# A change to a kernel

A Trainium2 kernel in raw Bass. Each change is traced through the code before it is run; then its result is given, and at the end why.

## The inputs

From the reference program:

~~~python
kernel_name = 'mk_adaln_attn_ffn_d1_seqx_r4_30e63d'
~~~

The reference program's inputs, by name, type and shape:

~~~text
x: float32 [64, 64, 256]
cond_8: float32 [64, 8]
L0_cond_W_base: float32 [256, 256]
L0_cond_b_base: float32 [256]
L0_cond_As: float32 [8, 16, 256]
L0_cond_Bs: float32 [8, 256, 16]
L0_attn_q_w: float32 [256, 256]
L0_attn_k_w: float32 [256, 256]
L0_attn_v_w: float32 [256, 256]
L0_attn_o_w: float32 [256, 256]
L0_attn_cs_w1: float32 [64, 256]
L0_attn_cs_b1: float32 [64]
L0_attn_cs_w2: float32 [16, 64]
L0_attn_cs_b2: float32 [16]
L0_attn_decay_params: float32 [16, 16]
L0_cond2_weight: float32 [8, 256, 256]
L0_cond2_mask: float32 [256, 256]
L0_cond2_bias: float32 [256]
L0_ffn_ln1_g: float32 [256]
L0_ffn_ln1_b: float32 [256]
L0_ffn_ln2_g: float32 [256]
L0_ffn_ln2_b: float32 [256]
L0_ffn_Wq: float32 [256, 256]
L0_ffn_Wk: float32 [256, 256]
L0_ffn_Wv: float32 [256, 256]
L0_ffn_Wo: float32 [256, 256]
L0_ffn_Wg: float32 [256, 8]
L0_ffn_W1: float32 [8, 256, 1024]
L0_ffn_b1: float32 [8, 1024]
L0_ffn_W2: float32 [8, 1024, 256]
L0_ffn_b2: float32 [8, 256]
~~~

## The kernel

This version passes the check below. Parts that the changes do not touch are left out, as marked.

~~~python
import concourse.bass as bass
from concourse import mybir
from contextlib import ExitStack
F32 = mybir.dt.float32
F16 = mybir.dt.float16
BF16 = mybir.dt.bfloat16
U32 = mybir.dt.uint32
I32 = mybir.dt.int32
ALU = mybir.AluOpType
ACT = mybir.ActivationFunctionType
AX_X = mybir.AxisListType.X
P = 128
B, T, D = 64, 64, 256
H, DH = 16, 16
E, R = 8, 16
F = 1024
CH = D // P
FC = F // P
GB = 4
GT = GB * T
NG = B // GB
NT = GT // P
# ... lines 23 to 34 stand in the diff
WE = 2 * D * F // P
W2_AT = WE // 2
W_SCALE = 256.0
DC = 64
# ... lines 39 to 43 left out
def bass_adaln_attn_ffn(nc, x_t, cond_t, w_base, b_base, lora_a, lora_b, wq, wk, wv, wo, cs_w1, cs_b1, cs_w2,
                        cs_b2, decay, c2_w, c2_mask, c2_bias, ln1_g, ln1_b, ln2_g, ln2_b, fq, fk, fv, fo, fg,
                        fw, fb1, fb2, ident_in, pad_ids, out):
    with ExitStack() as ctx:
        def sb(name, shape, dt=F32):
            return ctx.enter_context(nc.sbuf_tensor(name, shape, dt))
# ... lines 50 to 56 stand in the diff
        def carve(shape, dt=F32):
            n = 1
            for k in shape[1:]:
                n *= k
            words = n * (2 if dt in (F16, BF16) else 4) // 4
            a = arena[:, taken[0]:taken[0] + words]
            taken[0] += words
            assert taken[0] <= E * WE
            if dt != F32:
                a = a.bitcast(dt)
            names = "abcdefg"[:len(shape) - 1]
            if len(names) > 1:
                a = a.rearrange(f"p ({' '.join(names)}) -> p {' '.join(names)}", **dict(zip(names[1:], shape[2:])))
            return a
        xs = nc.dram_tensor("rows_by_expert", [NROWS, ROW // 2], I32, kind="Internal").ap()
        w_split = nc.dram_tensor("w_split", [P, E * 2, 2, W2_AT], F16, kind="Internal").ap()
        w_base_s = carve([P, CH, D])
# ... lines 74 to 84 stand in the diff
        cond_all = sb("cond_all", [P, E, B])
        b_base_s = sb("b_base_s", [P, CH])
        cs_b1_s = sb("cs_b1_s", [DC, 1])
        cs_b2_s = sb("cs_b2_s", [P, CH])
# ... lines 89 to 104 left out
        xt = carve([P, CH, GT])
        lora_h = carve([P, GT])
        y0t = carve([P, CH, GT])
        cs_h = carve([P, GT])
        lc = carve([P, CH * GT])
        lam = carve([P, CH * GT])
        lam_first = carve([P, CH * GT])
        cum = carve([P, CH * GT])
        cum_mid = carve([P, CH * GB])
        cum_inv = carve([P, CH * GT])
        v_decay = carve([P, GB, NR * CH, PW])
        k_decay = carve([P, CH, GB, 2, T])
# ... lines 117 to 124 stand in the diff
        q_block = carve([P, CH, GB, NR, T])
        q_pair = carve([P, CH, GB, 2, T], BF16)
# ... lines 127 to 135 stand in the diff
        mv = sb("mv", [P, NT, 2])
        var_e = sb("var_e", [P, NT])
        rstd = sb("rstd", [P, NT])
        row_max = sb("row_max", [P, GB, CH * NR])
# ... lines 140 to 143 left out
        top_i = sb("top_i", [P, NT, 8], U32)
        top_f = sb("top_f", [P, NT, 8])
        ex = sb("ex", [P, NT, E])
        ex_sum = sb("ex_sum", [P, NT])
        two_sum = sb("two_sum", [P, NT])
        pick = sb("pick", [P, NT, 2, E])
# ... lines 150 to 156 stand in the diff
        ones = sb("ones", [P, P])
        picked = sb("picked", [P, NT, E])
        rank = sb("rank", [P, NT, E])
        tot = sb("tot", [P, NT, E])
        before = sb("before", [P, NT + 1, E])
        region0 = sb("region0", [P, E])
        slot = sb("slot", [P, K, NT, E])
        pos_f = sb("pos_f", [P, K, NT])
# ... lines 165 to 179 stand in the diff
        past_n = sb("past_n", [P, NJT, E])
        tile_e = sb("tile_e", [P, NJT])
        tile_first = sb("tile_first", [P, NJT])
        tile_row = sb("tile_row", [P, NJT])
        tile_e_i = sb("tile_e_i", [P, NJT], I32)
        tile_row_i = sb("tile_row_i", [P, NJT], I32)
        ones8 = sb("ones8", [P, E])
        b1_all = sb("b1_all", [P, E, FC])
        b2_f = probs[0:1, :, :, :, :].rearrange("p b c r t -> p (b c r t)")[:, 0:E * D].rearrange("p (e d) -> p e d", e=E)
# ... lines 189 to 199 stand in the diff
                 "xg_made xg_used x1_ready x1_kept z_ready z_kept var_made rstd_made hn_made ht_ready ht_kept "
                 "qb_ready qb_kept kb_ready kb_kept vb_ready vb_kept smax_ready max_kept shift_made st_ready p_kept "
                 "pv_ready ctx_kept ctxt_ready ctxt_kept wo_ready z2_kept acc_made mt_ready mt_kept gate_ready lg_made "
                 "logits_kept ex_made stage_in split_made split_out m_made rows_made ranks_ready ranks_kept pos_made scattered acc_out "
                 "pads_out tables_made zero_rows t_ready xt_kept h_ready h_kept hid_split hi_made "
                 "ye_ready ye_kept added ").split()
        names += [f"srows_in{k}" for k in range(UNROLL)] + [f"w_in{e}" for e in range(E)]
        s = {n: sem(n) for n in names}
        CONSTS = 21
        DECAY_STEPS = 8
# ... lines 210 to 216 stand in the diff
            (w_base_s, w_base), (lora_a_s, lora_a), (lora_b_s, lora_b), (wq_s, wq), (wk_s, wk), (wv_s, wv),
            (wo_s, wo), (fq_s, fq), (fk_s, fk), (fv_s, fv), (fo_s, fo), (cs_w1_s, cs_w1), (cs_w2_s, cs_w2),
            (fg_s, fg), (c2_w_s, c2_w), (c2_mask_s, c2_mask), (cs_b1_s, cs_b1), (cs_b2_s, cs_b2),
            (decay_s, decay), (b_base_s, b_base), (ident, ident_in), (b1_all, fb1), (b2_f, fb2)]
        @block.sync
        def _(sp):
            for n in names:
                if n not in software:
                    sp.sem_inc(s[n], START)
            for dst, src in loads:
                sp.dma_start(dst[:], src).then_inc(s["weights_in"], 16)
            for j, src in enumerate((ln1_g, ln1_b)):
                sp.dma_start(lng[:, j, :], src).then_inc(s["weights_in"], 16)
            sp.dma_start(c2_bias_s[:], c2_bias.partition_broadcast(P)).then_inc(s["weights_in"], 16)
            sp.dma_start(cond_all[:], cond_t.partition_broadcast(P)).then_inc(s["weights_in"], 16)
            for e in range(E):
                sp.dma_start(cond_er[e * R:(e + 1) * R, :], cond_t[e, :].partition_broadcast(R)).then_inc(s["weights_in"], 16)
            for j in range(2):
                sp.dma_start(ln2_rows[:, j, :], (ln2_g, ln2_b)[j].partition_broadcast(P)).then_inc(s["weights_in"], 16)
            sp.wait_ge(s["consts_made"], START + CONSTS)
            sp.dma_start(out[NTOK:NTOK + P, :], zeros[:, :]).then_inc(s["zero_rows"], 16)
            sp.dma_start(pad_row[:, ID_AT:ID_AT + 2].bitcast(I32), pad_ids).then_inc(s["zero_rows"], 16)
            sp.dma_start(xt[:, :, :], x_t[:, :, 0:GT]).then_inc(s["xt_in"], 16)
            def weights_in(i):
                sp.wait_ge(s["split_made"], START + i)
                sp.dma_start(stage[:, :], fw[:, bass.ds(i, 1), :].rearrange("p e w -> p (e w)")).then_inc(s["stage_in"], 16)
            def halves_out(i):
                sp.wait_ge(s["split_made"], START + i + 1)
                sp.dma_start(w_split[:, bass.ds(i, 1), :, :].rearrange("p e s w -> p (e s) w"),
                             halves[:, :, :]).then_inc(s["split_out"], 16)
            def x_in(i):
                sp.wait_ge(s["x1t_kept"], START + i)
                sp.dma_start(xt[:, :, :], x_t[:, :, bass.ds(i * GT, GT)]).then_inc(s["xt_in"], 16)
            weights_in(0)
            x_in(1)
            with sp.Fori(2, NG) as i:
# ... lines 253 to 288 stand in the diff
            nc.gpsimd.memset(par_mask[:], 1.0).then_inc(s["consts_made"], 1)
            nc.gpsimd.memset(causal[:], 1.0).then_inc(s["consts_made"], 1)
            nc.gpsimd.memset(same_head[:], 1.0).then_inc(s["consts_made"], 1)
# ... lines 292 to 295 left out
            nc.gpsimd.memset(pad_row[:], 0.0).then_inc(s["consts_made"], 1)
            nc.gpsimd.memset(ones_h[:], 1.0).then_inc(s["consts_made"], 1)
# ... lines 298 to 306 left out
            pool.wait_ge(s["consts_made"], START + 18)
            nc.gpsimd.affine_select(out=lower[:, :], in_=lower[:, :], compare_op=ALU.is_gt, fill=0.0,
                                    base=0, pattern=[[1, P]], channel_multiplier=-1).then_inc(s["consts_made"], 1)
            pool.wait_ge(s["consts_made"], START + 19)
            for half in range(2):
                rows_ = slice(half * T, half * T + T)
                nc.gpsimd.affine_select(out=causal[rows_, :], in_=causal[rows_, :], compare_op=ALU.is_ge, fill=0.0,
                                        base=0, pattern=[[1, T]], channel_multiplier=-1).then_inc(s["consts_made"], 1)
                pool.wait_ge(s["consts_made"], START + 20 + half)
            pool.wait_ge(s["consts_made"], START + CONSTS)
            pool.wait_ge(s["mask_done"], START + 6)
            G = nc.gpsimd
            def then(ins, name, i, k):
                ins.then_inc(s[name], 1)
                pool.wait_ge(s[name], i * 2 + (START + k))
            def tick(n):
                pool.wait_ge(s["ticks"], START + n)
                G.tensor_tensor(pool_tick[:, 0:1], pool_tick[:, 1:2], pool_tick[:, 1:2], ALU.mult).then_inc(s["ticks"], 1)
            def first_norm(i):
                pool.wait_ge(s["var_made"], START + i * 2 + 1)
                G.tensor_tensor(rstd[:], var_e[:], expo[:], ALU.pow).then_inc(s["rstd_made"], 1)
            def scale_weights(i):
                pool.wait_ge(s["stage_in"], START + i * 16 + 16)
                then(G.tensor_tensor(stage[:, :], stage[:, :], scale_w[:, 0:1].to_broadcast([P, W2_AT]), ALU.mult), "split_steps", i, 1)
            def split_weights(i):
                pool.wait_ge(s["split_out"], START + i * 16)
                then(G.tensor_tensor(halves[:, 0, :], stage[:, :], scale_w[:, 1:2].to_broadcast([P, W2_AT]), ALU.add), "split_steps", i, 2)
                G.tensor_tensor(halves[:, 1, :], stage[:, :], halves[:, 0, :], ALU.subtract).then_inc(s["split_made"], 1)
            def shifts(i):
                for b in range(GB):
                    pool.wait_ge(s["max_kept"], START + i * GB + b + 1)
                    if b >= 2:
                        pool.wait_ge(s["st_ready"], START + i * GB + b - 1)
                    G.tensor_tensor(shift[:, b % 2, :, :], row_max[:, b, :].unsqueeze(2).to_broadcast([P, CH * NR, T]),
                                    diag_ones[:, :].unsqueeze(1).to_broadcast([P, CH * NR, T]), ALU.mult).then_inc(s["shift_made"], 1)
            def second_norm(i):
                pool.wait_ge(s["var_made"], START + i * 2 + 2)
                G.tensor_tensor(rstd[:], var_e[:], expo[:], ALU.pow).then_inc(s["rstd_made"], 1)
                pool.wait_ge(s["hn_made"], START + i * (2 * NT) + 2 * NT)
                then(G.tensor_tensor(m_tm[:, :, :], hn[:, :, :], ln2_rows[:, 0, :].unsqueeze(1).to_broadcast([P, NT, D]), ALU.mult), "row_steps", i, 1)
                G.tensor_tensor(m_tm[:, :, :], m_tm[:, :, :], ln2_rows[:, 1, :].unsqueeze(1).to_broadcast([P, NT, D]), ALU.add).then_inc(s["m_made"], 1)
            def expert_rows(i):
                pool.wait_ge(s["m_made"], START + i + 1)
                pool.wait_ge(s["scattered"], 16 + i * (K * NT * 16))
                then(G.tensor_tensor(rows[:, :, 0:D], m_tm[:, :, :], scale_w[:, 1:2].unsqueeze(2).to_broadcast([P, NT, D]), ALU.add), "row_steps", i, 2)
                G.tensor_tensor(rows[:, :, D:2 * D], m_tm[:, :, :], rows[:, :, 0:D], ALU.subtract).then_inc(s["rows_made"], 1)
            def scatter(i):
                pool.wait_ge(s["rows_made"], START + i + 1)
                pool.wait_ge(s["pos_made"], START + i + 1)
                tick(i)
                for t in range(NT):
                    for k in range(K):
                        G.indirect_dma_start(out=xs[:, :], out_offset=bass.IndirectOffsetOnAxis(ap=pos_u[:, k, t:t + 1], axis=0),
                                             in_=rows[:, t, :].bitcast(I32), in_offset=None).then_inc(s["scattered"], 16)
# ... lines 361 to 371 left out
            pool.wait_ge(s["zero_rows"], START + 32)
            pool.wait_ge(s["mask_done"], START + 6)
            G.indirect_dma_start(out=xs[:, :], out_offset=bass.IndirectOffsetOnAxis(ap=alone_pos[:, :], axis=0),
                                 in_=pad_row[:, :].bitcast(I32), in_offset=None).then_inc(s["scattered"], 16)
            G.indirect_dma_start(out=out[:, :], out_offset=bass.IndirectOffsetOnAxis(ap=pad_row[:, ID_AT:ID_AT + 2].bitcast(U32), axis=0),
                                 in_=zeros[:, :], in_offset=None, compute_op=ALU.add).then_inc(s["added"], 16)
            groups(0, finish=False, send=False)
            groups(1, send=False)
            with pool.Fori(2, NG) as h:
                groups(h)
            second_norm(NG - 1)
# ... lines 383 to 400 stand in the diff
                return nc.tensor.matmul(o, l, r, start=first, stop=last, skip_group_check=True)
            def wait(name, v):
                pe.wait_ge(s[name], START + v)
# ... lines 404 to 407 left out
            def project(o, w, x):
                for n in range(CH):
                    for c in range(CH):
                        last = mm(o[:, n * GT:(n + 1) * GT], w[:, c, n * P:(n + 1) * P], x[:, c, :], c == 0, c == CH - 1)
                return last
            def project_tokens(o, w, x):
                for t in range(NT):
                    for c in range(CH):
                        last = mm(o[:, t * D:(t + 1) * D], x[:, c, t * P:(t + 1) * P], w[:, c, :], c == 0, c == CH - 1)
                return last
            def to_features(o, x):
                for c in range(CH):
                    for t in range(NT):
                        last = nc.tensor.transpose(o[:, c * GT + t * P:c * GT + (t + 1) * P], x[:, t, c * P:(c + 1) * P], ident[:, :])
                return last
            def lora(i):
                wait("xt_in", i * 16 + 16)
                wait("s_kept", i * GB)
                for c in range(CH):
                    last = mm(bank[0][:, 0:GT], lora_a_s[:, c, :], xt[:, c, :], c == 0, c == CH - 1)
# ... lines 428 to 438 left out
            def decay_first(i):
                wait("y0_kept", i + 1)
                wait("x1t_kept", i)
# ... lines 442 to 477 left out
            def x1_to_tokens(i):
                wait("x1t_kept", i + 1)
# ... lines 480 to 483 left out
                last.then_inc(s["x1_ready"], 1)
            def mixed(i, g):
# ... lines 486 to 492 left out
                last.then_inc(s["z_ready"] if g == E - 1 else s["xg_used"], 1)
            def first_norm(i):
                wait("x1_kept", i + 1)
                wait("hn_made", i * (2 * NT) + NT)
                to_features(bank[5], hn).then_inc(s["ht_ready"], 1)
            def softmax_operands(i):
                wait("ht_kept", i + 1)
                wait("logits_kept", i)
                project(bank[6], fq_s, ht).then_inc(s["qb_ready"], 1)
                wait("ctxt_kept", i)
                project(bank[7], fk_s, ht).then_inc(s["kb_ready"], 1)
                wait("z_kept", i + 1)
                project_tokens(bank[4], fv_s, ht).then_inc(s["vb_ready"], 1)
# ... lines 506 to 539 left out
            def context_to_features(i):
                wait("p_kept", i * GB + GB)
                wait("ctx_kept", i * NT + NT)
                to_features(bank[7], ctxn).then_inc(s["ctxt_ready"], 1)
            def context_projection(i):
                wait("ctxt_kept", i + 1)
                project_tokens(bank[4], fo_s, ctx_t).then_inc(s["wo_ready"], 1)
# ... lines 547 to 549 left out
            def gating(i):
# ... lines 551 to 554 left out
                last.then_inc(s["gate_ready"], 1)
            def ranks(i):
                wait("lg_made", i + 1)
                pk = picked[:, :, :].rearrange("p t e -> p (t e)")
                mm(bank[3][:, 0:NT * E], lower[:, :], pk, True, True)
                mm(bank[3][:, NT * E:2 * NT * E], ones[:, :], pk, True, True).then_inc(s["ranks_ready"], 1)
# ... lines 561 to 625 left out
            wait("ranks_kept", NG)
            wait("mt_kept", NG)
            wait("tables_made", 3)
# ... lines 629 to 680 stand in the diff
                act.wait_ge(s[name], START + v)
            A = nc.scalar.activation
            wait("weights_in", W_IN)
            A(base_t[:, :], decay_s[:, :], ACT.Tanh, scale=0.5).then_inc(s["derived"], 1)
# ... lines 685 to 692 left out
            def keep_y0(i):
                wait("y0_ready", i + 1)
                wait("q_ready", i)
                for o in range(CH):
                    last = A(y0t[:, o, :], bank[1][:, o * GT:(o + 1) * GT], ACT.Identity, bias=b_base_s[:, o:o + 1])
                last.then_inc(s["y0_kept"], 1)
            def keep_decay_first(i):
                wait("cs1_ready", i + 1)
                A(cs_h[0:DC, :], bank[2][0:DC, 0:GT], ACT.Tanh, bias=cs_b1_s[:, :]).then_inc(s["cs1_kept"], 1)
            def keep_decay_second(i):
                wait("cs2_ready", i + 1)
                wait("k_kept", i)
                for c in range(CH):
                    last = A(lc[:, c * GT:(c + 1) * GT], bank[0][:, c * GT:(c + 1) * GT], ACT.Tanh, scale=0.5, bias=half_b2[:, c:c + 1])
# ... lines 707 to 711 left out
            def keep_y(i):
                wait("y_ready", i + 1)
                wait("o_ready", i)
                nc.scalar.copy(yt[:, :, :], bank[1][:, :].rearrange("p (c t) -> p c t", c=CH)).then_inc(s["y_kept"], 1)
            def keep_x1(i):
                wait("acc_out", i * 16)
                wait("x1_ready", i + 1)
                nc.scalar.copy(acc[:, :, :], bank[5][:, :].rearrange("p (t d) -> p t d", t=NT)).then_inc(s["x1_kept"], 1)
            def keep_norm(i):
                wait("ht_ready", i + 1)
                wait("gate_ready", i)
                for c in range(CH):
                    last = A(ht[:, c, :], bank[5][:, c * GT:(c + 1) * GT], ACT.Identity, scale=lng[:, 0, c:c + 1], bias=lng[:, 1, c:c + 1])
                last.then_inc(s["ht_kept"], 1)
# ... lines 726 to 735 left out
            def keep_softmax_values(i):
                wait("vb_ready", i + 1)
                wait("pv_ready", i * NT)
                keep_values(bank[4], v_pair).then_inc(s["vb_kept"], 1)
            def exponentials(i, b):
                wait("st_ready", i * GB + b + 1)
                A(probs[:, b, :, :, :].rearrange("p c r t -> p (c r t)"), bank[7 if b % 2 == 0 else 4][:, :], ACT.Exp,
                  scale=float(DH) ** -0.5).then_inc(s["p_kept"], 1)
# ... lines 744 to 749 left out
            def router(i):
                wait("lg_made", i + 1)
                A(ex[:, :, :], lg[:, :, :], ACT.Exp).then_inc(s["ex_made"], 1)
            def put_out(i):
                wait("acc_made", i + 1)
                act.dma_start(out[bass.ds(i * GT, GT), :].rearrange("(n p) d -> p n d", p=P), acc[:, :, :]).then_inc(s["acc_out"], 16)
            def groups(i, finish=True, begin=True):
# ... lines 757 to 769 left out
                if begin:
                    keep_y(i)
# ... lines 772 to 780 left out
            keep_y(0)
# ... lines 782 to 787 left out
            put_out(NG - 1)
            wait("tables_made", 3)
            wait("split_made", NG)
# ... lines 791 to 804 stand in the diff
                hidden(i, False)
        @block.vector
        def _(dve):
            V = nc.vector
            steps = {"setup_steps": 0, "decay_steps": 0, "ffn_steps": 0, "route_steps": 0, "table_steps": 0}
            def wait(name, v):
                dve.wait_ge(s[name], (16 if name in software else START) + v)
            def then(ins, name, base=0):
                steps[name] += 1
                ins.then_inc(s[name], 1)
                dve.wait_ge(s[name], base + (START + steps[name]))
            def step(ins):
                then(ins, "setup_steps")
            def tick():
                V.tensor_copy(tick_s[:, 0:1], tick_s[:, 1:2])
# ... lines 820 to 822 left out
            V.memset(region0[:, :], 0.0)
# ... lines 824 to 826 left out
            V.memset(scale_w[:, 0:1], W_SCALE)
            V.memset(scale_w[:, 1:2], 0.0)
            V.tensor_copy(pid[:, :], pid_u[:, :])
            V.tensor_copy(id_h[:, :], ident[:, :])
# ... lines 831 to 837 stand in the diff
            step(V.tensor_scalar(b2_f[:, :, :], b2_f[:, :, :], W_SCALE, None, ALU.mult))
            step(V.tensor_copy(b2_s[:, 0, :, :], b2_f[:, :, :]))
            step(V.tensor_tensor(b2_s[:, 1, :, :], b2_f[:, :, :], b2_s[:, 0, :, :], ALU.subtract))
            for half in range(2):
                rows_ = slice(half * T, half * T + T)
                V.memset(same_head[rows_, 1 - half, :], 0.0)
                V.memset(v_pair[rows_, :, :, PV + half:PV + half + 1], 1.0)
                V.tensor_copy(diag_ones[rows_, :], ident[rows_, rows_]).then_inc(s["mask_done"], 1)
            V.tensor_reduce(par_mask[:, 0:1], ident[:, :].rearrange("p (q a f) -> p q a f", a=2, f=DH)[:, :, 0, :], mybir.AxisListType.XY, ALU.add).then_inc(s["mask_done"], 1)
            V.tensor_reduce(par_mask[:, 1:2], ident[:, :].rearrange("p (q a f) -> p q a f", a=2, f=DH)[:, :, 1, :], mybir.AxisListType.XY, ALU.add).then_inc(s["mask_done"], 1)
            V.tensor_scalar(half_b2[:], cs_b2_s[:], 0.5, None, ALU.mult).then_inc(s["mask_done"], 1)
            step(V.tensor_tensor(c2_w_s[:, :, :, :], c2_w_s[:, :, :, :],
                                 c2_mask_s[:, :, :].unsqueeze(2).to_broadcast([P, CH, E, D]), ALU.mult))
            wait("derived", 1)
            step(V.tensor_scalar(base_t[:, :], base_t[:, :], 0.5, 0.5, ALU.mult, ALU.add))
            V.tensor_scalar(base_11[:, :], base_t[:, :], 1.1, None, ALU.mult)
            V.tensor_scalar(base_01[:, :], base_t[:, :], 0.1, None, ALU.mult).then_inc(s["mask_done"], 1)
            wait("mask_done", 6)
            def keep_lora(i):
                wait("lora_ready", i + 1)
                wait("y0_ready", i)
                V.scalar_tensor_tensor(out=lora_h[:, :].rearrange("p (b t) -> p b t", t=T), in0=bank[0][:, 0:GT].rearrange("p (b t) -> p b t", t=T),
                                       scalar=LORA_SCALE, in1=cond_er[:, bass.ds(i * GB, GB)].unsqueeze(2).to_broadcast([P, GB, T]),
                                       op0=ALU.mult, op1=ALU.mult).then_inc(s["lora_kept"], 1)
            def decays(i):
# ... lines 863 to 876 left out
                first = cum[:, :].rearrange("p (n t) -> p n t", t=T)[:, :, 0:HALF]
# ... lines 878 to 896 left out
            def keep_scores(i, b):
                wait("s_ready", i * GB + b + 1)
                wait("y_ready", i)
                V.tensor_tensor(s_decay[:, b, :, :, :].rearrange("p c r t -> p (c r) t"),
                                bank[3 * (b % 2)][:, :].rearrange("p (n t) -> p n t", t=T),
                                causal[:, :].unsqueeze(1).to_broadcast([P, CH * NR, T]), ALU.mult).then_inc(s["s_kept"], 1)
            def keep_x1t(i):
                wait("o_ready", i + 1)
                wait("xg_made", i * E)
                wait("x1_ready", i)
                V.tensor_tensor(x1t[:, :, :], bank[2][:, :].rearrange("p (c t) -> p c t", c=CH), xt[:, :, :], ALU.add).then_inc(s["x1t_kept"], 1)
            def mix_operand(i, g):
                if g == 0:
                    wait("x1t_kept", i + 1)
                if g >= 2:
                    wait("xg_used", i * (E - 1) + g - 1)
                else:
                    wait("z_ready", i)
                V.tensor_tensor(xg[:, g % 2, :, :].rearrange("p c (b t) -> p c b t", t=T),
                                x1t[:, :, :].rearrange("p c (b t) -> p c b t", t=T),
                                cond_all[:, g, bass.ds(i * GB, GB)].unsqueeze(1).unsqueeze(3).to_broadcast([P, CH, GB, T]), ALU.mult).then_inc(s["xg_made"], 1)
            def ffn_step(ins, i):
                then(ins, "ffn_steps", i * FFN_STEPS)
            def norm(i, k):
# ... lines 921 to 927 left out
                V.tensor_scalar(var_e[:, :], mv[:, :, 1], EPS, None, ALU.add).then_inc(s["var_made"], 1)
            def normalise(i, k):
                wait("rstd_made", i * 2 + k + 1)
                wait("ht_ready", i + k)
                for t in range(NT):
                    V.tensor_scalar(hn[:, t, :], z[:, t, :], mv[:, t, 0:1], rstd[:, t:t + 1], ALU.subtract, ALU.mult).then_inc(s["hn_made"], 1)
            def keep_z(i):
                steps["ffn_steps"] = 0
                wait("z_ready", i + 1)
                V.tensor_tensor(z[:, :, :], bank[4][:, :].rearrange("p (t d) -> p t d", t=NT),
                                c2_bias_s[:, :].unsqueeze(1).to_broadcast([P, NT, D]), ALU.add).then_inc(s["z_kept"], 1)
# ... lines 939 to 958 left out
            def keep_weighted(i, t):
# ... lines 960 to 963 left out
                V.tensor_tensor(ctxn[:, t, :].rearrange("p (h a f) -> p h a f", a=2, f=DH),
                                pv[:, :, 0:PV].rearrange("p h (a f) -> p h a f", a=2),
                                sum_inv[:, t, :, :].unsqueeze(3).to_broadcast([P, CH * NR, 2, DH]), ALU.mult).then_inc(s["ctx_kept"], 1)
            def keep_z2(i):
                wait("wo_ready", i + 1)
                V.tensor_tensor(z[:, :, :], bank[4][:, :].rearrange("p (t d) -> p t d", t=NT), z[:, :, :], ALU.add).then_inc(s["z2_kept"], 1)
                wait("z2_kept", i + 1)
                norm(i, 1)
            def finish_z2(i):
                normalise(i, 1)
                wait("x1_kept", i + 1)
                V.tensor_tensor(acc[:, :, :], acc[:, :, :], z[:, :, :], ALU.add).then_inc(s["acc_made"], 1)
            def keep_logits(i):
                wait("gate_ready", i + 1)
                V.tensor_copy(lg[:, :, :], bank[6][:, 0:NT * E].rearrange("p (t e) -> p t e", e=E)).then_inc(s["logits_kept"], 1)
            def route(i):
# ... lines 980 to 997 left out
                V.tensor_tensor(picked[:, :, :], pick[:, :, 0, :], pick[:, :, 1, :], ALU.add).then_inc(s["lg_made"], 1)
                wait("lg_made", i + 1)
            def rank_rows(i):
# ... lines 1001 to 1009 left out
                wait("scattered", i * (K * NT * 16))
# ... lines 1011 to 1086 left out
            finish_z2(NG - 1)
            keep_logits(NG - 1)
            route(NG - 1)
            rank_rows(NG - 1)
# ... lines 1091 to 1101 stand in the diff
            link(V.tensor_tensor(past[:, :, :], tiles_to[:, :].unsqueeze(1).to_broadcast(bc_e),
                                 tile_j[:, :].unsqueeze(2).to_broadcast(bc_e), ALU.is_le))
            link(V.tensor_tensor(past_n[:, :, :], past[:, :, :], n_tiles[:, :].unsqueeze(1).to_broadcast(bc_e), ALU.mult))
# ... lines 1105 to 1111 stand in the diff
            link(V.tensor_scalar(tile_e[:, :], tile_e[:, :], float(E - 1), None, ALU.min))
# ... lines 1113 to 1151 stand in the diff
            keep_y(NI - 1, UNROLL - 1, expert(NI - 1, UNROLL - 1), False)
def kernel(x, cond_8, L0_cond_W_base, L0_cond_b_base, L0_cond_As, L0_cond_Bs, L0_attn_q_w, L0_attn_k_w, L0_attn_v_w,
           L0_attn_o_w, L0_attn_cs_w1, L0_attn_cs_b1, L0_attn_cs_w2, L0_attn_cs_b2, L0_attn_decay_params,
# ... lines 1155 to 1164 left out
    arrays = {
# ... lines 1166 to 1174 left out
        "cs_w2": np.repeat(t(L0_attn_cs_w2), DH, axis=1),
# ... lines 1176 to 1193 left out
    order = ("x_t cond_t w_base b_base lora_a lora_b wq wk wv wo cs_w1 cs_b1 cs_w2 cs_b2 decay c2_w c2_mask c2_bias "
             "ln1_g ln1_b ln2_g ln2_b fq fk fv fo fg fw fb1 fb2 ident_in pad_ids").split()
# ... lines 1196 to 1200 left out
~~~

## The check

Each version is built for the chip and then run in the instruction-level simulator with its race detector on. The run must end, and the outputs must be finite and agree with the reference within bounds. A version can fail by a data race, a semaphore race, a deadlock, NaN or inf, wrong values, a read of memory that it has not written, or a refusal by the build. The simulator fills memory that was never written with NaN and refuses most reads of bytes that still belong to an earlier tile. The race detector takes semaphore waits and drains, with what follows from them, as order. Queue order serves between TensorE's matmuls and transposes, except in the row-tile case below; on another engine it does not order a compute instruction's write after an earlier compute instruction's read, whatever the distance. It also counts as data races, when nothing orders them, two engines on one PSUM bank and 32-partition quadrant, reads included; two matmuls from different row tiles of one tiling mode into one bank and quadrant; and two Pool instructions in which different Q7 cores both read or both write the same 16 partitions, the cores being counted from each operand's start partition. A wait on an engine's compute instruction covers its earlier compute instructions. Most reads of SBUF or PSUM bytes last written under another tensor's name are refused, padding included.

## Change 1, to the kernel above

~~~diff
--- before.py
+++ after.py
@@ -23,12 +23,16 @@
 NR = 4
 NTOK = B * T
 K = 2
-REGION = NTOK + P
-NROWS = E * REGION + P
-NJ = NTOK * K // P + E
+ST = 2
+TB = ST * P
+REGION = NTOK + TB
+NROWS = E * REGION + TB
+NJ = NTOK * K // TB + E
 UNROLL = 4
 NI = NJ // UNROLL
 NJT = NJ + UNROLL
+NK = NTOK // TB + 1
+HC = 4
 G_AT = 2 * D
 ID_AT = G_AT + 2 * E
 ROW = ID_AT + 2
@@ -50,7 +54,7 @@
         def sem(name):
             return ctx.enter_context(nc.semaphore(name))
         bank = [ctx.enter_context(nc.psum_tensor(f"bank{i}", [P, 512], F32)) for i in range(8)]
-        tbank = [b[:, 0:2 * CH * P // 2].bitcast(F16) for b in bank[6:8]]
+        tbank = [b[:, :].bitcast(F16).rearrange("p (q t) -> p q t", t=TB) for b in bank[6:8]]
         w_all = sb("w_all", [P, E, 2, 2, W2_AT], F16)
         arena = w_all[:, :, :, :, :].rearrange("p e k s w -> p (e k s w)").bitcast(F32)
         taken = [0]
@@ -74,11 +78,9 @@
         lora_a_s = carve([P, CH, P])
         lora_b_s = carve([P, D])
         wq_s, wk_s, wv_s, wo_s = [carve([P, CH, D]) for n in ("wq_s", "wk_s", "wv_s", "wo_s")]
-        fq_s, fk_s, fv_s, fo_s = [carve([P, CH, D]) for n in ("fq_s", "fk_s", "fv_s", "fo_s")]
         cs_w1_s = sb("cs_w1_s", [P, CH, DC])
         cs_w2_s = sb("cs_w2_s", [DC, D])
         fg_s = sb("fg_s", [P, CH, E])
-        c2_w_s = carve([P, CH, E, D])
         c2_mask_s = sb("c2_mask_s", [P, CH, D])
         c2_bias_s = sb("c2_bias_s", [P, D])
         cond_er = sb("cond_er", [P, B])
@@ -117,8 +119,10 @@
         q_decay = carve([P, CH, GB, NR, T])
         s_decay = carve([P, GB, CH, NR, T])
         yt = carve([P, CH, GT])
+        c2_w_s = carve([P, CH, E, D])
+        xg = carve([P, 2, CH, GT])
         x1t = carve([P, CH, GT])
-        xg = carve([P, 2, CH, GT])
+        fq_s, fk_s, fv_s, fo_s = [carve([P, CH, D]) for n in ("fq_s", "fk_s", "fv_s", "fo_s")]
         ht = carve([P, CH, GT])
         v_pair = carve([P, GB, NR * CH, PW])
         k_pair = carve([P, CH, GB, 2, T])
@@ -127,9 +131,9 @@
         k_block = carve([P, CH, GB, NR, T], BF16)
         probs = carve([P, GB, CH, NR, T])
         ctx_t = carve([P, CH, GT])
-        hn = sb("hn", [P, NT, D])
-        z = sb("z", [P, NT, D])
-        ctxn = sb("ctxn", [P, NT, D])
+        hn = carve([P, NT, D])
+        z = carve([P, NT, D])
+        ctxn = carve([P, NT, D])
         tick_s = sb("tick_s", [P, 2])
         pool_tick = sb("pool_tick", [P, 2])
         stats = sb("stats", [P, NT, 6])
@@ -150,7 +154,8 @@
         m_tm = sb("m_tm", [P, NT, D])
         acc = sb("acc", [P, NT, D])
         stage = sb("stage", [P, W2_AT])
-        halves = sb("halves", [P, 2, W2_AT], F16)
+        hid_s = sb("hid_s", [P, 2, 2, FC, TB], F16)
+        halves = hid_s[:, 0, :, :, :].rearrange("p s f t -> p s (f t)")
         rows = sb("rows", [P, NT, ROW], F16)
         ln2_rows = sb("ln2_rows", [P, 2, D])
         lower = sb("lower", [P, P])
@@ -165,15 +170,15 @@
         pos_u = sb("pos_u", [P, K, NT], U32)
         tok_g = sb("tok_g", [P, NT])
         pad_row = sb("pad_row", [P, ROW], F16)
-        pad_pos = sb("pad_pos", [P, E], U32)
+        pad_at = sb("pad_at", [P, E], I32)
         alone_pos = sb("alone_pos", [P, 1], U32)
-        pad_pos_f = sb("pad_pos_f", [P, E])
+        pad_at_f = sb("pad_at_f", [P, E])
         pid_u = sb("pid_u", [P, 1], I32)
         pid = sb("pid", [P, 1])
-        tile_k = sb("tile_k", [P, NTOK // P + 1])
+        tile_k = sb("tile_k", [P, NK])
         tile_ku = sb("tile_ku", [P, NJT], I32)
         tile_j = sb("tile_j", [P, NJT])
-        cmp_k = sb("cmp_k", [P, E, NTOK // P + 1])
+        cmp_k = sb("cmp_k", [P, E, NK])
         n_tiles = sb("n_tiles", [P, E])
         tiles_to = sb("tiles_to", [P, E])
         past = sb("past", [P, NJT, E])
@@ -189,11 +194,10 @@
         b2_s = sb("b2_s", [1, 2, E, D], F16)
         ones_h = sb("ones_h", [1, P], F16)
         id_h = sb("id_h", [P, P], F16)
-        srows = sb("srows", [P, UNROLL, ROW], F16)
-        sxt = sb("sxt", [P, 2, 2 * CH, P], F16)
-        hid = stage[:, :].rearrange("p (k f t) -> p k f t", k=2, f=FC)
-        hid_s = halves[:, :, :].rearrange("p s w -> p (s w)").rearrange("p (k s f t) -> p k s f t", k=2, s=2, f=FC)
-        ys = sb("ys", [P, 2, D])
+        srows = sb("srows", [P, UNROLL, ST, ROW], F16)
+        sxt = sb("sxt", [P, 2, 2 * CH, TB], F16)
+        hid = stage[:, :].rearrange("p (f t) -> p f t", f=FC)
+        ys = sb("ys", [P, ST, D])
         names = ("weights_in xt_in consts_made mask_done derived setup_steps decay_steps ffn_steps route_steps table_steps row_steps split_steps ticks "
                  "lora_ready lora_kept y0_ready y0_kept cs1_ready cs1_kept cs2_ready lc_kept v_ready v_kept "
                  "k_ready k_kept q_ready q_kept s_ready s_kept y_ready y_kept o_ready x1t_kept "
@@ -210,7 +214,7 @@
         FFN_STEPS = 6
         ROUTE_STEPS = 18
         START = 1
-        software = ("scattered", "added", "pads_out")
+        software = ("scattered", "added")
         HALF = T // 2
         block = ctx.enter_context(nc.Block())
         loads = [
@@ -253,36 +257,54 @@
                 x_in(i)
                 halves_out(i - 2)
                 weights_in(i - 1)
+            def expert_in(e):
+                sp.dma_start(w_all[:, e, :, :, :], w_split[:, 2 * e:2 * e + 2, :, :]).then_inc(s[f"w_in{e}"], 16)
             halves_out(NG - 2)
             weights_in(NG - 1)
+            sp.wait_ge(s["split_out"], START + (NG - 1) * 16)
+            sp.wait_ge(s["x1t_kept"], START + NG)
+            sp.wait_ge(s["stage_in"], START + NG * 16)
+            for e in range(3):
+                expert_in(e)
+            sp.wait_ge(s["z_ready"], START + NG)
+            expert_in(3)
+            sp.wait_ge(s["x1_ready"], START + NG)
+            sp.wait_ge(s["ht_kept"], START + NG)
+            sp.wait_ge(s["vb_ready"], START + NG)
+            expert_in(4)
             halves_out(NG - 1)
             sp.wait_ge(s["split_out"], START + NG * 16)
-            sp.wait_ge(s["acc_out"], START + NG * 16)
+            sp.wait_ge(s["acc_made"], START + NG)
+            sp.wait_ge(s["gate_ready"], START + NG)
+            for e in range(5, E):
+                expert_in(e)
+            sp.wait_ge(s["zero_rows"], START + 32)
             sp.wait_ge(s["scattered"], 16 + NG * K * NT * 16)
-            sp.wait_ge(s["lg_made"], START + NG)
-            sp.wait_ge(s["gate_ready"], START + NG)
-            sp.wait_ge(s["rows_made"], START + NG)
-            sp.wait_ge(s["zero_rows"], START + 32)
-            sp.wait_ge(s["xt_in"], START + NG * 16)
+            sp.wait_ge(s["tables_made"], START + 1)
+            pads = pad_row[:, :].bitcast(I32)
             for e in range(E):
-                sp.dma_start(w_all[:, e, :, :, :], w_split[:, 2 * e:2 * e + 2, :, :]).then_inc(s[f"w_in{e}"], 16)
-                if e == 0:
-                    sp.wait_ge(s["pads_out"], E * 16)
-                    sp.wait_ge(s["tables_made"], START + 2)
+                at = sp.value_load(pad_at[0:1, e:e + 1], min_val=0, max_val=E * REGION)
+                for n in range(ST):
+                    sp.dma_start(xs[bass.ds(at + n * P, P), :], pads).then_inc(s["pads_out"], 16)
+            sp.dma_start(xs[E * REGION + P:NROWS, :], pads).then_inc(s["pads_out"], 16)
+            sp.wait_ge(s["pads_out"], START + (E * ST + 1) * 16)
+            sp.wait_ge(s["tables_made"], START + 3)
             def load(i, k):
                 j = i * UNROLL + k
                 row = sp.value_load(tile_row_i[0:1, bass.ds(j, 1)], min_val=0, max_val=E * REGION)
-                sp.dma_start(srows[:, k, :].bitcast(I32), xs[bass.ds(row, P), :]).then_inc(s[f"srows_in{k}"], 16)
+                sp.dma_start(srows[:, k, :, :].bitcast(I32),
+                             xs[bass.ds(row, TB), :].rearrange("(n p) w -> p n w", p=P)).then_inc(s[f"srows_in{k}"], 16)
             for k in range(UNROLL):
                 load(0, k)
             with sp.Fori(1, NI) as i:
                 for k in range(UNROLL):
-                    sp.wait_ge(s["added"], 16 + (i * UNROLL + (k - UNROLL + 1)) * 16)
+                    sp.wait_ge(s["added"], 16 + (i * UNROLL + (k - UNROLL + 1)) * (ST * 16))
                     load(i, k)
-            sp.wait_ge(s["added"], 16 + (NJ - UNROLL + 1) * 16)
+            sp.wait_ge(s["added"], 16 + (NJ - UNROLL + 1) * (ST * 16))
             load(NI, 0)
-            sp.wait_ge(s["added"], 16 + NJ * 16)
+            sp.wait_ge(s["added"], 16 + NJ * ST * 16)
             sp.wait_ge(s["srows_in0"], START + (NI + 1) * 16)
+            sp.wait_ge(s["acc_out"], START + NG * 16)
         W_IN = 16 * (len(loads) + 2 + 2 + E + 2)
         @block.gpsimd
         def _(pool):
@@ -383,18 +405,17 @@
             scatter(NG - 2)
             expert_rows(NG - 1)
             scatter(NG - 1)
-            pool.wait_ge(s["tables_made"], START + 1)
-            for e in range(E):
-                G.indirect_dma_start(out=xs[:, :], out_offset=bass.IndirectOffsetOnAxis(ap=pad_pos[:, e:e + 1], axis=0),
-                                     in_=pad_row[:, :].bitcast(I32), in_offset=None).then_inc(s["pads_out"], 16)
+            pool.wait_ge(s["acc_out"], START + NG * 16)
             with pool.Fori(0, NI) as i:
                 for k in range(UNROLL):
-                    j = i * UNROLL + k
-                    pool.wait_ge(s["added"], 16 + j * 16)
-                    pool.wait_ge(s["ye_kept"], START + j + 1)
-                    tick(NG + j)
-                    G.indirect_dma_start(out=out[:, :], out_offset=bass.IndirectOffsetOnAxis(ap=srows[:, k, ID_AT:ID_AT + 2].bitcast(U32), axis=0),
-                                         in_=ys[:, k % 2, :], in_offset=None, compute_op=ALU.add).then_inc(s["added"], 16)
+                    for st in range(ST):
+                        j = i * (UNROLL * ST) + (k * ST + st)
+                        pool.wait_ge(s["added"], 16 + j * 16)
+                        pool.wait_ge(s["ye_kept"], START + j + 1)
+                        tick(NG + j)
+                        G.indirect_dma_start(out=out[:, :],
+                                             out_offset=bass.IndirectOffsetOnAxis(ap=srows[:, k, st, ID_AT:ID_AT + 2].bitcast(U32), axis=0),
+                                             in_=ys[:, st, :], in_offset=None, compute_op=ALU.add).then_inc(s["added"], 16)
         @block.tensor
         def _(pe):
             def mm(o, l, r, first, last):
@@ -629,52 +650,54 @@
             def transposes(i, k):
                 wait(f"srows_in{k % UNROLL}", (i + k // UNROLL) * 16 + 16)
                 for q in range(2 * CH):
-                    last = nc.tensor.transpose(tbank[k % 2][:, q * P:(q + 1) * P], srows[:, k % UNROLL, q * P:(q + 1) * P], id_h[:, :])
+                    for st in range(ST):
+                        last = nc.tensor.transpose(tbank[k % 2][:, q, st * P:(st + 1) * P],
+                                                   srows[:, k % UNROLL, st, q * P:(q + 1) * P], id_h[:, :])
                 last.then_inc(s["t_ready"], 1)
             def up(i, k, e, first):
                 j = i * UNROLL + k
                 x = sxt[:, k % 2, :, :]
                 wait("xt_kept", j + 1)
-                for hf in range(2):
-                    if not (first and k < 2):
-                        wait("h_kept", i * (2 * UNROLL) + (2 * k + hf - 3))
-                    for f in range(4):
-                        o = bank[2 * (k % 2) + hf][:, f * P:(f + 1) * P]
-                        at = (hf * 4 + f) * P
-                        n = 0
+                for n in range(HC):
+                    if not (first and k == 0):
+                        wait("h_kept", j * HC + (n + 1 - HC))
+                    for f in range(2 * n, 2 * n + 2):
+                        o = bank[n][:, (f % 2) * TB:(f % 2 + 1) * TB]
                         for c in range(CH):
                             for ws, xsi in ((0, 0), (0, 1), (1, 0)):
-                                w = w_all[:, bass.ds(e, 1), 0, ws, c * F + at:c * F + at + P].rearrange("p o w -> p (o w)")
-                                last = mm(o, w, x[:, xsi * CH + c, :], n == 0, n == 5)
-                                n += 1
+                                w = w_all[:, bass.ds(e, 1), 0, ws, c * F + f * P:c * F + (f + 1) * P].rearrange("p o w -> p (o w)")
+                                last = mm(o, w, x[:, xsi * CH + c, :], c == 0 and ws == 0 and xsi == 0, c == CH - 1 and ws == 1)
                     last.then_inc(s["h_ready"], 1)
-            def down(i, k, e):
+            def down(i, k, e, first):
                 j = i * UNROLL + k
-                wait("hid_split", j * 2 + 2)
-                o = bank[4 + k % 2][:, 0:D]
-                for sp_ in range(2):
-                    mm(o, ones_h[:, :], b2_s[:, sp_, bass.ds(e, 1), :].rearrange("p o w -> p (o w)"), sp_ == 0, False)
-                for f in range(FC):
-                    for ws, hs in ((0, 0), (0, 1), (1, 0)):
-                        w = w_all[:, bass.ds(e, 1), 1, ws, f * D:(f + 1) * D].rearrange("p o w -> p (o w)")
-                        last = mm(o, hid_s[:, k % 2, hs, f, :], w, False, f == FC - 1)
-                last.then_inc(s["ye_ready"], 1)
+                if not first:
+                    wait("ye_kept", j * ST)
+                wait("hid_split", j * HC + HC)
+                for st in range(ST):
+                    o = bank[4 + st][:, 0:D]
+                    for half in range(2):
+                        mm(o, ones_h[:, :], b2_s[:, half, bass.ds(e, 1), :].rearrange("p o w -> p (o w)"), half == 0, False)
+                    for f in range(FC):
+                        for ws, hs in ((0, 0), (0, 1), (1, 0)):
+                            w = w_all[:, bass.ds(e, 1), 1, ws, f * D:(f + 1) * D].rearrange("p o w -> p (o w)")
+                            last = mm(o, hid_s[:, k % 2, hs, f, st * P:(st + 1) * P], w, False, f == FC - 1 and ws == 1)
+                    last.then_inc(s["ye_ready"], 1)
             def expert(i, k):
-                j = i * UNROLL + k
-                return pe.value_load(tile_e_i[0:1, bass.ds(j, 1)], min_val=0, max_val=E - 1)
+                return pe.value_load(tile_e_i[0:1, bass.ds(i * UNROLL + k, 1)], min_val=0, max_val=E - 1)
             def body(i, first):
+                e = {k: expert(i, k) for k in range(0 if first else -1, UNROLL)}
                 for k in range(UNROLL):
-                    up(i, k, expert(i, k), first)
+                    up(i, k, e[k], first)
                     transposes(i, k + 1)
                     if not (first and k == 0):
-                        down(i, k - 1, expert(i, k - 1))
+                        down(i, k - 1, e[k - 1], first and k == 1)
             for e in range(E):
                 wait(f"w_in{e}", 16)
             transposes(0, 0)
             body(0, True)
             with pe.Fori(1, NI) as i:
                 body(i, False)
-            down(NI - 1, UNROLL - 1, expert(NI - 1, UNROLL - 1))
+            down(NI - 1, UNROLL - 1, expert(NI - 1, UNROLL - 1), False)
         @block.scalar
         def _(act):
             def wait(name, v):
@@ -791,14 +814,15 @@
             wait("split_out", NG * 16)
             def hidden(i, first):
                 for k in range(UNROLL):
-                    e = act.value_load(tile_e_i[0:1, bass.ds(i * UNROLL + k, 1)], min_val=0, max_val=E - 1)
-                    for hf in range(2):
-                        wait("h_ready", i * (2 * UNROLL) + 2 * k + hf + 1)
-                        if not (first and k < 2):
-                            wait("hid_split", i * (2 * UNROLL) + (2 * k + hf - 3))
-                        for f in range(4):
-                            last = A(hid[:, k % 2, hf * 4 + f, :], bank[2 * (k % 2) + hf][:, f * P:(f + 1) * P], ACT.Gelu_apprx_tanh,
-                                     scale=1.0 / W_SCALE, bias=b1_all[:, bass.ds(e, 1), hf * 4 + f])
+                    j = i * UNROLL + k
+                    e = act.value_load(tile_e_i[0:1, bass.ds(j, 1)], min_val=0, max_val=E - 1)
+                    for n in range(HC):
+                        wait("h_ready", j * HC + (n + 1))
+                        if not (first and k == 0):
+                            wait("hid_split", j * HC + (n + 1 - HC))
+                        for f in range(2 * n, 2 * n + 2):
+                            last = A(hid[:, f, :], bank[n][:, (f % 2) * TB:(f % 2 + 1) * TB], ACT.Gelu_apprx_tanh,
+                                     scale=1.0 / W_SCALE, bias=b1_all[:, bass.ds(e, 1), f])
                         last.then_inc(s["h_kept"], 1)
             hidden(0, True)
             with act.Fori(1, NI) as i:
@@ -831,7 +855,7 @@
             V.tensor_copy(tile_j[:, :], tile_ku[:, :])
             step(V.tensor_copy(iota8[:, :], iota8u[:, :]))
             V.tensor_scalar(alone_pos[:, :], pid[:, :], float(E * REGION), None, ALU.add)
-            V.tensor_scalar(tile_k[:, :], tile_j[:, 0:NTOK // P + 1], float(P), None, ALU.mult)
+            V.tensor_scalar(tile_k[:, :], tile_j[:, 0:NK], float(TB), None, ALU.mult)
             step(V.tensor_scalar(region0[:, :], iota8[:, :], float(REGION), None, ALU.mult))
             step(V.tensor_scalar(tok_g[:, :], tile_j[:, 0:NT], float(P), None, ALU.mult))
             step(V.tensor_scalar(tok_g[:, :], tok_g[:, :], pid[:, 0:1], None, ALU.add))
@@ -1091,11 +1115,10 @@
             def link(ins):
                 then(ins, "table_steps")
             count = before[:, 0, :]
-            link(V.tensor_tensor(pad_pos_f[:, :], count, region0[:, :], ALU.add))
-            link(V.tensor_scalar(pad_pos_f[:, :], pad_pos_f[:, :], pid[:, 0:1], None, ALU.add))
-            V.tensor_copy(pad_pos[:, :], pad_pos_f[:, :]).then_inc(s["tables_made"], 1)
-            link(V.tensor_tensor(cmp_k[:, :, :], count.unsqueeze(2).to_broadcast([P, E, NTOK // P + 1]),
-                                 tile_k[:, :].unsqueeze(1).to_broadcast([P, E, NTOK // P + 1]), ALU.is_gt))
+            link(V.tensor_tensor(pad_at_f[:, :], count, region0[:, :], ALU.add))
+            V.tensor_copy(pad_at[:, :], pad_at_f[:, :]).then_inc(s["tables_made"], 1)
+            link(V.tensor_tensor(cmp_k[:, :, :], count.unsqueeze(2).to_broadcast([P, E, NK]),
+                                 tile_k[:, :].unsqueeze(1).to_broadcast([P, E, NK]), ALU.is_gt))
             link(V.tensor_reduce(n_tiles[:, :], cmp_k[:, :, :], AX_X, ALU.add))
             link(V.tensor_tensor_scan(tiles_to[:, :], ones8[:, :], n_tiles[:, :], 0.0, ALU.mult, ALU.add))
             bc_e = [P, NJT, E]
@@ -1105,7 +1128,7 @@
             V.tensor_reduce(tile_e[:, :], past[:, :, :], AX_X, ALU.add)
             link(V.tensor_reduce(tile_first[:, :], past_n[:, :, :], AX_X, ALU.add))
             link(V.tensor_tensor(tile_row[:, :], tile_j[:, :], tile_first[:, :], ALU.subtract))
-            link(V.tensor_scalar(tile_row[:, :], tile_row[:, :], float(P), None, ALU.mult))
+            link(V.tensor_scalar(tile_row[:, :], tile_row[:, :], float(TB), None, ALU.mult))
             link(V.scalar_tensor_tensor(out=tile_row[:, :], in0=tile_e[:, :], scalar=float(REGION), in1=tile_row[:, :],
                                         op0=ALU.mult, op1=ALU.add))
             link(V.tensor_scalar(tile_row[:, :], tile_row[:, :], float(E * REGION), None, ALU.min))
@@ -1113,39 +1136,40 @@
             V.tensor_copy(tile_row_i[:, :], tile_row[:, :]).then_inc(s["tables_made"], 1)
             V.tensor_copy(tile_e_i[:, :], tile_e[:, :]).then_inc(s["tables_made"], 1)
             wait("tables_made", 3)
-            def keep_xt(i, k):
+            def keep_xt(i, k, first):
                 j = i * UNROLL + k
                 wait("t_ready", j + 1)
-                if not (isinstance(i, int) and j < 2):
-                    wait("h_ready", 2 * j - 2)
-                V.tensor_copy(sxt[:, k % 2, :, :], tbank[k % 2][:, :].rearrange("p (q t) -> p q t", t=P)).then_inc(s["xt_kept"], 1)
-            def split_hidden(i, k, hf, first):
+                if not (first and k < 2):
+                    wait("h_ready", j * HC - HC)
+                V.tensor_copy(sxt[:, k % 2, :, :], tbank[k % 2][:, :, :]).then_inc(s["xt_kept"], 1)
+            def split_hidden(i, k, n, first):
                 j = i * UNROLL + k
-                fs = slice(hf * 4, hf * 4 + 4)
-                wait("h_kept", 2 * j + hf + 1)
+                fs = slice(2 * n, 2 * n + 2)
+                wait("h_kept", j * HC + (n + 1))
                 if not (first and k < 2):
-                    wait("ye_ready", j - 1)
-                V.tensor_copy(hid_s[:, k % 2, 0, fs, :], hid[:, k % 2, fs, :]).then_inc(s["hi_made"], 1)
-                wait("hi_made", 2 * j + hf + 1)
-                V.tensor_tensor(hid_s[:, k % 2, 1, fs, :], hid[:, k % 2, fs, :], hid_s[:, k % 2, 0, fs, :], ALU.subtract).then_inc(s["hid_split"], 1)
+                    wait("ye_ready", j * ST - ST)
+                V.tensor_copy(hid_s[:, k % 2, 0, fs, :], hid[:, fs, :]).then_inc(s["hi_made"], 1)
+                wait("hi_made", j * HC + (n + 1))
+                V.tensor_tensor(hid_s[:, k % 2, 1, fs, :], hid[:, fs, :], hid_s[:, k % 2, 0, fs, :], ALU.subtract).then_inc(s["hid_split"], 1)
             def keep_y(i, k, e, first):
-                j = i * UNROLL + k
-                wait("ye_ready", j + 1)
-                if not (first and k < 2):
-                    wait("added", (j - 1) * 16)
-                gate = srows[:, k % UNROLL, G_AT:ID_AT].bitcast(F32)[:, bass.ds(e, 1)]
-                V.tensor_scalar(ys[:, k % 2, :], bank[4 + k % 2][:, 0:D], gate, 1.0 / W_SCALE, ALU.mult, ALU.mult).then_inc(s["ye_kept"], 1)
+                for st in range(ST):
+                    j = i * (UNROLL * ST) + (k * ST + st)
+                    wait("ye_ready", j + 1)
+                    if not first:
+                        wait("added", (j + 1 - ST) * 16)
+                    gate = srows[:, k % UNROLL, st, G_AT:ID_AT].bitcast(F32)[:, bass.ds(e, 1)]
+                    V.tensor_scalar(ys[:, st, :], bank[4 + st][:, 0:D], gate, 1.0 / W_SCALE, ALU.mult, ALU.mult).then_inc(s["ye_kept"], 1)
             def expert(i, k):
                 return dve.value_load(tile_e_i[0:1, bass.ds(i * UNROLL + k, 1)], min_val=0, max_val=E - 1)
             def body(i, first):
                 for k in range(UNROLL):
-                    split_hidden(i, k, 0, first)
-                    keep_xt(i, k + 1)
-                    split_hidden(i, k, 1, first)
+                    for n in range(HC):
+                        split_hidden(i, k, n, first)
+                    keep_xt(i, k + 1, first)
                     if not (first and k == 0):
-                        keep_y(i, k - 1, expert(i, k - 1), first)
+                        keep_y(i, k - 1, expert(i, k - 1), first and k == 1)
             wait("split_out", NG * 16)
-            keep_xt(0, 0)
+            keep_xt(0, 0, True)
             body(0, True)
             with dve.Fori(1, NI) as i:
                 body(i, False)
~~~

### Trace

1. Hunks in order.
- Constants: ST=2, TB=256, REGION=4352, NROWS=35072, NJ=40, NI=10, NJT=44, NK=17, HC=4.
- `tbank`: whole banks 6 and 7 as F16 [P,4,256].
- Carve order: `c2_w_s`, `xg`, `x1t`, `fq_s..fo_s` move behind `yt`; `hn`, `z`, `ctxn` move into the arena.
- `hid_s` becomes a tensor; `halves` is its slot 0.
- `pad_at` replaces `pad_pos`; `tile_k`, `cmp_k` use NK.
- `srows`, `sxt`, `ys` widen; `hid` is single-buffered in `stage`.
- `pads_out` leaves `software`.
- SP: `expert_in` in three stages, pad rows from SP, `load` of TB rows.
- Pool: pad scatter removed, wait on `acc_out` added, ST accumulating DMAs per tile.
- PE, ACT, DVE: four hidden chunks in banks 0 to 3, `down` in banks 4 and 5.

2. Space. The moved and resized tensors change SBUF per partition by: `hn`, `z`, `ctxn` −6144 bytes; `hid_s` 16384 against 8192, +8192; `srows` (ROW=530) 8480 against 4240, +4240; `sxt` +2048; `tile_k` and `cmp_k` −576. Net growth is 7760 bytes. Some declarations are left out, so the total cannot be formed.

3. Arena map. WE=4096 words per expert, so expert e overwrites words 4096e to 4096e+4095. PW is not printed; its use as `PV + half` with a 2×DH value block suggests about 34, so `v_decay` is 32·PW≈1088 words.
- Weights: `w_base_s` 512, `lora_a_s` 256, `lora_b_s` 256, four of 512: end 3072.
- `xt`, `lora_h`, `y0t`, `cs_h`: end 4608. `lc`, `lam`, `lam_first`, `cum`, `cum_mid` (8), `cum_inv`: end 7176.
- `v_decay` to 8264, `k_decay` 1024 to 9288, `q_decay` 2048 to 11336, `s_decay` 2048 to 13384, `yt` to 13896.
- `c2_w_s` 4096 to 17992, `xg` to 19016, `x1t` to 19528, `fq..fo` to 21576 (`fq` 19528, `fk` 20040, `fv` 20552, `fo` 21064).
- Then `ht` 22088, `v_pair` 23176, `k_pair` 24200, `q_block` 26248, `q_pair` 26760, `k_block` 27784, `probs` 29832, `ctx_t` 30344, `hn`, `z`, `ctxn` 31880. This is under 32768 with PW=34, so the assert holds for any PW up to 47.

4. Experts 0 to 2 cover words 0 to 12287: weights through part of `s_decay`. Is every access finished? SP waits `x1t_kept` ≥ START+NG. `keep_x1t(15)` reads `xt` itself and waits `o_ready` 16, which covers earlier PE reads, and those followed the DVE and ACT writes of the decay stage. `split_out` ≥ 1+15·16 is the full count of `halves_out(0..14)`, since `halves_out(15)` is not yet issued; experts 0 to 2 need halves 0 to 5. Closed by `sp.wait_ge(s["x1t_kept"], START + NG)`.

5. Expert 3 covers 12288 to 16383: rest of `s_decay`, `yt`, the front of `c2_w_s`. `z_ready` 16 is the last matmul of `mixed(15, 7)`, the last reader of `c2_w_s`. No conflict.

6. Expert 4 covers 16384 to 20479: rest of `c2_w_s`, `xg`, `x1t`, `fq_s` and 440 words of `fk_s`. `x1t` is read by `mix_operand` (before `z_ready`) and `x1_to_tokens` (`x1_ready`). `fq_s` and `fk_s` are read by `project` ahead of `vb_ready` on the same engine. Could `fo_s` fall inside? It starts at 19976+32·PW, which is below 20480 only for PW<16, and the value block alone holds 32. The wait on `vb_ready` suffices.

7. Experts 5 to 7 cover 20480 up: `fo_s`, `ht`, `probs`, `hn`, `z`, `ctxn`. The waits removed here include `rows_made`, `lg_made`, `xt_in`, `acc_out`, `scattered`. `hn` is newly in the arena and Pool reads it: `G.tensor_tensor(m_tm, hn, ...)` in `second_norm(15)`. SP waits `acc_made` 16, which follows `normalise` and the read of `z` on DVE but not the Pool read. It also waits `gate_ready` 16. The names `m_made`, `mt_ready`, `mt_kept`, `gate_ready` and the function between `context_projection` and `gating` point to gating consuming the transposed `m_tm`, which would order it after the Pool read. Those lines are left out, so this link cannot be confirmed. `halves_out(15)` waits `split_made` 16, which does not order that read, since Pool issues `second_norm(15)` after the split.

8. Pads. Each `at` is count+region start; rows `at` to `at+255` stay inside the 4352-row region for count ≤ 4096. The last tile of an expert reads at most 255 rows past count, all padded. The spare block E·REGION.. gets its first 128 rows from `alone_pos` and the rest from the added DMA. `scattered` ≥ 16+16·2·2·16=1040 is the full total. `pads_out` now gets START; 17 DMAs give 1+272, waited in full. Pad rows with the same partition carry the same id, but each accumulating DMA takes 128 rows of one `st` block: real rows then pad partitions 0.., or the tail of pad block 0 followed by the head of block 1. A 128-row window of the periodic pads never repeats a partition, so indices stay unique, as the Trainium skill, DMA: Bandwidth & Descriptors, requires.

9. `added` and `srows`. `load(1,0)` waits 16+1·32=48: both adds of tile 0. Pool issues add j only after `added` ≥ 16+16j, so one DMA is in flight at a time. Adds follow `ye_kept`, covering the gate read and, through `ye_ready`, the transposes. The first add follows `acc_out` on Pool. `keep_y` with j=2 waits 16+16: add 0, the reader of `ys[:,0]`. j=79 waits 16+78·16, add 77, same slot. The final count is 16+80·16, matching SP.

10. PE against ACT. `up` tile j chunk n waits `h_kept` 4j+n−3: tile 1 chunk 0 waits 1, the read of bank 0 by tile 0. Two groups share a bank, but the first completes before the second `start`, which clears bits and leaves data, per the Trainium skill, PSUM — Partial Sum Buffer. ACT waits `hid_split` 4j+n−3, the subtract of the previous tile's same chunk, covering both reads of `hid`.

11. `hid_s` and `sxt`. `split_hidden` for tile 2 waits `ye_ready` 2, the end of `down(0)`. `keep_xt` for tile 2 waits `h_ready` 4, the end of `up(0)`. `transposes` of tile j+1 overwrites the bank of tile j−1 after `up(j)` waited `xt_kept` j+1. `down(j)` waits `ye_kept` 2j, both reads of tile j−1. `halves` is free after `split_out` 256 on DVE; `stage` after `split_made` on ACT. An F16 transpose block of 128 elements is word-aligned, and 1024 F16 fill the bank exactly.

12. Cycles. PE order: up0, T1, up1, T2, down0, up2. DVE order: xt0, split0, xt1, split1, xt2, y0, split2. `up1` needs xt1, after split0, which needs only ACT tile 0. `down0` needs split0. `split2` needs down0; `down1` needs y0, issued before split2. SP waits on `z_ready` before `halves_out(15)`; earlier splits need only `split_out` up to 15·16, already issued. No cycle.

13. Registers. PE now holds five `value_load` results per trip; the Trainium skill does not say how many fit.

14. No printed line gives a certain fault. The riskiest new access is the load of expert 7 over `hn`, closed only by `sp.wait_ge(s["gate_ready"], START + NG)` through unprinted lines; space is second. The forecast is a pass.

Verdict before the run: it passes the check (chance of passing: 62 in 100).

### Result

The version passed the check.

## Why change 1 passed

A near version failed with a data race:

~~~text
RaceCondition: Single-core race (core 0)
READ(out) without proper synchronization with prior op WRITE(out) that updates acc_out to 257, but this READ only waited on acc_out >= 241. Both are SDMA packets (numbered per (queue, engine) ring, over the whole run, in the order their producers registered them): prior is packets on HWDGE queue of Activation (qActDynamicHW) engines 0,1,2,3,4,5,6,7,8,9,10,11,12,13,14,15 (#15 on engine 0); current is packet #69 on SWDGE queue 0 (qPoolDynamic) engine 0: different DMA queues, and nothing but a waited semaphore orders packets across queues. Remedy: wait the earlier DMA's semaphore before issuing t [cut]
[cut]
~~~

From that version to this one:

~~~diff
--- before.py
+++ after.py
@@ -406,4 +406,5 @@
             expert_rows(NG - 1)
             scatter(NG - 1)
+            pool.wait_ge(s["acc_out"], START + NG * 16)
             with pool.Fori(0, NI) as i:
                 for k in range(UNROLL):
~~~

The exposed place is `out`. ACT's `put_out(NG - 1)` writes the last group's rows with a plain DMA, and Pool's `indirect_dma_start(out=out[:, :], ... compute_op=ALU.add)` then reads and rewrites rows of `out`. Before the change SP waited on `acc_out` ahead of the `w_all` loads and PE waited on every `w_in{e}`, so each add of the expert loop followed that store through `ye_ready` and `ye_kept`. The change moves SP's wait to the end, behind the `added` waits, where it orders no add.

The line that restores the order is `pool.wait_ge(s["acc_out"], START + NG * 16)`, which is 1+16·16=257. The near version lacks it, and its message names a write on `qActDynamicHW` that updates `acc_out` to 257 against a read on `qPoolDynamic` that had waited only for 241. That is 1+15·16, likely inherited from `wait("acc_out", i * 16)` in `keep_x1` for i=15 through `x1_kept` and `acc_made`.

The rule comes from the message: only a waited semaphore orders packets across DMA queues. The Trainium skill, DMA: Bandwidth & Descriptors, agrees, and adds that an accumulating DMA holds nothing between its read and its write, so a write landing in between is lost. That effect on a chip was not run.

The trace in hindsight. Step 9 held the deciding line, "The first add follows `acc_out` on Pool", but gave no count (257) and did not tie it to the wait step 7 lists as removed; step 14 ranked `hn` and space as the risks instead.

Step 1 is false in "`srows`, `sxt`, `ys` widen": `ys` goes from `[P, 2, D]` to `[P, ST, D]` with ST=2, the same size. It is also false in "`expert_in` in three stages": the code issues experts 0 to 2, then 3, then 4, then 5 to 7, which is four. `xg` and `x1t` already stood behind `yt` and only swap places.

Step 2 is false in its net growth. NJT falls from 76 to 44, so the seven `[P, NJT]` tensors shrink by 896 bytes and `past` and `past_n` by 2048, which makes the net over the printed lines 7760−2944=4816 bytes.

Step 7's list of removed waits omits `zero_rows`, `pads_out` and `tables_made`, whose waits the change moves behind the expert loads. The other recounts of steps 3 to 13 hold.

Steps 3 and 6 rested on a guessed PW; steps 2, 4, 5, 6 and 7 on left-out lines. The pass settles, for the build and the simulator, the space, the arena assert, the five `value_load` results and the order of expert 7's load after Pool's read of `hn`.

To carry over. When a change moves or drops a semaphore wait ahead of a load to start it earlier, list every later access that was ordered only through that wait. To add with an accumulating DMA onto rows that another queue stores first, order it after the full count of that store's semaphore.
